# A change to a kernel

A Trainium2 kernel in raw Bass. Each change is traced through the code before it is run; then its result is given, and at the end why.

## The inputs

From the reference program:

~~~python
kernel_name = 'mk_early_fusion_d2_tok_img256_r4_02622d'
~~~

The reference program's inputs, by name, type and shape:

~~~text
x: float32 [8, 3, 64, 64]
txt: float32 [8, 77, 64]
L0_tok_ln1_g: float32 [192]
L0_tok_ln1_b: float32 [192]
L0_tok_W1: float32 [192, 64]
L0_tok_b1: float32 [64]
L0_tok_ln2_g: float32 [64]
L0_tok_ln2_b: float32 [64]
L0_tok_Wp1: float32 [64, 64]
L0_tok_bp1: float32 [64]
L0_tok_lnp_g: float32 [64]
L0_tok_lnp_b: float32 [64]
L0_tok_Wp2: float32 [64, 64]
L0_tok_bp2: float32 [64]
L0_attn_ln_g: float32 [64]
L0_attn_ln_b: float32 [64]
L0_attn_w_qkv: float32 [64, 768]
L0_attn_w_out: float32 [256, 64]
L0_attn_b_out: float32 [64]
L0_attn_res_kernel: float32 [8, 1, 33, 1]
L0_ffn_Wr: float32 [64, 8]
L0_ffn_br: float32 [8]
L0_ffn_ln_g: float32 [8, 64]
L0_ffn_ln_b: float32 [8, 64]
L0_ffn_W1: float32 [8, 64, 256]
L0_ffn_b1: float32 [8, 256]
L0_ffn_W2: float32 [8, 256, 64]
L0_ffn_b2: float32 [8, 64]
L1_attn_e: float32 [4, 512, 64]
L1_attn_p: float32 [512, 64]
L1_attn_ln_scale: float32 [64]
L1_attn_W_q: float32 [8, 64, 64]
L1_attn_W_k: float32 [8, 64, 64]
L1_attn_W_v: float32 [8, 64, 64]
L1_attn_W_o: float32 [64, 512]
L1_attn_gamma: float32 [1, 8, 1, 1]
L1_ffn_sW1: float32 [64, 64]
L1_ffn_sb1: float32 [64]
L1_ffn_sW2: float32 [64, 128]
L1_ffn_sb2: float32 [128]
L1_ffn_sW3: float32 [128, 64]
L1_ffn_sb3: float32 [64]
L1_ffn_eW1: float32 [4, 64, 128]
L1_ffn_eb1: float32 [4, 128]
L1_ffn_eW2: float32 [4, 128, 64]
L1_ffn_eb2: float32 [4, 64]
L1_ffn_eW3: float32 [4, 64, 64]
L1_ffn_eb3: float32 [4, 64]
L1_ffn_gW: float32 [64, 4]
L1_ffn_gb: float32 [4]
~~~

## The kernel

This version passes the check below. Parts that the changes do not touch are left out, as marked.

~~~python
from contextlib import ExitStack
import numpy as np
import concourse.bass as bass
from concourse import mybir
F32 = mybir.dt.float32
F32R = mybir.dt.float32r
ALU = mybir.AluOpType
ACT = mybir.ActivationFunctionType
AX = mybir.AxisListType
B = 8
D = 64
NI = 64
NX = 77
# ... lines 14 to 19 left out
NL = LM - ZL + 1
U = NI + NX + 1
UT = U // 2
KP = 96
UL = U + KP
H = 8
DH = 32
SC = DH ** -0.5
TAPS = 33
HALO = TAPS // 2
CW = 304
NP = 270
TT = 90
NT = 3
SW = NL + DH
# ... lines 35 to 37 left out
E0 = 8
# ... lines 39 to 41 left out
C_ID, C_CEN, C_AVG, C_AVP, C_D, C_NS, C_IOTA, C_EPS, C_EPS2, C_DV, C_KW, C_II, C_SEL = (
    0, 128, 192, 320, 448, 539, 571, 579, 580, 581, 582, 584, 648)
# ... lines 44 to 69 left out
V_FG, V_FB = 12, 20
V_W = 28
# ... lines 72 to 77 stand in the diff
    0, 16, 17, 21, 23, 31, 33, 41, 45, 111, 175, 431, 687, 943, 1071, 2095, 2099, 2100)
# ... lines 79 to 85 stand in the diff
LOOP4 = ["d_x", "d_q2", "d_q", "d_k", "d_qa", "d_ka", "d_sq", "d_v", "d_vm", "d_s", "d_cl", "d_e", "d_pv", "d_half", "d_res"]
LOOP5 = ["g_l1", "g_s1", "g_h1", "g_l2", "g_s2", "g_h2", "g_gate", "g_gb", "g_l3", "g_yg", "g_ga", "g_hf", "g_fin", "g_os", "g_put"]
def program(nc, xpatch, txt, w1, ln1, vec, mat, wide, const, out):
    with ExitStack() as ctx:
        def sb(name, shape, dt=F32):
            return ctx.enter_context(nc.sbuf_tensor(name, shape, dt))
        sems = {}
        def sem(name):
            if name not in sems:
                sems[name] = nc.alloc_semaphore(name=name)
            return sems[name]
# ... lines 97 to 99 left out
            nc.all_engine_barrier()
# ... lines 101 to 107 stand in the diff
        G1A = sb("G1A", [128, 2])
        G1B = sb("G1B", [D, 2])
        ident = CO[:, C_ID:C_ID + 128]
        NG = sb("NG", [128, H + 2])
# ... lines 112 to 120 left out
        def fs(name, shape, dt=F32):
            return first.enter_context(nc.sbuf_tensor(name, shape, dt))
# ... lines 123 to 141 left out
        def atb(name, i, o, n, k):
            return i * (2 * n) + (o * n + k + 1 + FREE.get(name, 0))
# ... lines 144 to 151 left out
        def need(eng, *waits):
            for name, value in waits:
                eng.wait_ge(sem(name), value)
            eng.wait_ge(s_load, 16)
# ... lines 156 to 167 left out
        def ln_act(act, tag, chunks, width, twice):
# ... lines 169 to 172 left out
            for p in range(chunks // 2):
                act.wait_ge(sem(tag + "_var"), p + 1)
                for n, t in enumerate(twice):
                    nc.scalar.activation(LST[:, p, n, 0:width], PS[:, 4 + p, 0:width],
                                         ACT.Sqrt, scale=1.0 + EPS if t else 1.0,
# ... lines 178 to 189 stand in the diff
                                                ALU.mult).then_inc(sem(tag + "_done"), 1)
        S = ExitStack()
        def ts(name, shape, dt=F32):
            return S.enter_context(nc.sbuf_tensor(name, shape, dt))
# ... lines 194 to 198 left out
        XQ1 = ts("XQ1", [D, 512])
# ... lines 200 to 205 stand in the diff
        LST = ts("LST", [128, 2, 2, 2 * U])
# ... lines 207 to 213 left out
        with nc.Block() as block:
            @block.sync
            def _(sp):
# ... lines 217 to 228 left out
                sp.dma_start(flat[D:128, 0:B * CW - 1], flat[0:D, 1:B * CW]).then_inc(sem("seq_shift"), 16)
                sp.wait_ge(sem("seq_shift"), 16)
            @block.scalar
# ... lines 232 to 238 stand in the diff
                act.wait_ge(sem("p_var"), 1)
                nc.scalar.activation(XS[:, :], PS[:, 1, :], ACT.Sqrt, bias=col(CO, C_EPS)).then_inc(sem("p_std"), 1)
# ... lines 241 to 258 left out
            def _(pool):
# ... lines 260 to 266 left out
                for t in range(2):
                    wo = WI[:, X_WO + t * D:X_WO + (t + 1) * D].unsqueeze(1).broadcast_to([128, TAPS, D])
                    kd = WI[:, X_KD + t * TAPS:X_KD + (t + 1) * TAPS].unsqueeze(2).broadcast_to([128, TAPS, D])
# ... lines 270 to 284 stand in the diff
                    pool.wait_ge(sem("w_high"), k + 1)
                    nc.gpsimd.tensor_tensor(WL[:, y:y + n], w, WH[:, y:y + n], ALU.subtract
# ... lines 287 to 293 left out
            def _(pe):
# ... lines 295 to 308 left out
                pe.wait_ge(sem("mats"), 16)
                nc.tensor.matmul(PS[0:D, 3, :], MA[0:D, W_P1:W_P1 + D], TN[:, :], start=True, stop=True).then_inc(sem("tok2"), 1)
                ln_pe(pe, "tp", half_tk, (sem("tok2_b"), 1), 2, TS // 2)
                pe.wait_ge(sem("silu"), 1)
# ... lines 313 to 323 stand in the diff
# ... lines 324 to 326 left out
                    for t in range(2):
                        last = nc.tensor.matmul(PS[:, TAP_BANKS[c % 3], 0:w], WI[:, X_WVT + t * 128:X_WVT + (t + 1) * 128],
# ... lines 329 to 335 stand in the diff
            def _(dve):
                v = nc.vector
                dve.wait_ge(sem("p_mean"), 1)
                v.tensor_tensor(XC0[:, :], XA0[:, :], PS[:, 0, :], ALU.subtract).then_inc(sem("p_cent"), 1)
                v.tensor_tensor(XC1[:, :], XA1[:, :], PS[0:D, 0, :], ALU.subtract).then_inc(sem("p_cent"), 1)
# ... lines 341 to 386 left out
                v.tensor_scalar(NG[:, :], WI[:, X_GAM:X_GAM + H + 2], -1.0, None, ALU.mult)
                v.tensor_tensor(FB1[:, :], PS[:, 3, 0:2 * E0], WI[:, X_B1:X_B1 + 2 * E0], ALU.add).then_inc(sem("fb1"), 1)
# ... lines 389 to 406 stand in the diff
# ... lines 407 to 453 left out
            def _(dve):
# ... lines 455 to 478 left out
                with dve.Fori(0, B // 2) as i:
                    for o in range(2):
                        need(dve, ("n_cs", at(i, 2, o + 1)))
                        sums = PS[0:NL, 4 + 2 * o:6 + 2 * o, 0:4 * NL].rearrange("p q (k n) -> p q k n", k=4)
                        top = MX2[:, o, :].rearrange("p (q k) -> p q k", k=4)
                        v.tensor_reduce(top, sums[:, :, :, 1:NL], AX.X, ALU.max).then_inc(sem("n_c1"), 1)
                        need(dve, ("n_c1", at(i, 2, o + 1)))
                        v.scalar_tensor_tensor(out=CM[:, bass.ds(i * 2 + o, 1), :].rearrange("p a (q k) -> p q (a k)", k=4),
                                               in0=sums[:, :, :, 0], scalar=1.0 / ROOT, in1=top,
                                               op0=ALU.mult, op1=ALU.max).then_inc(sem("n_cm"), 1)
                dve.wait_ge(sem("n_cm"), B + 2)
                v.tensor_reduce(MX2[:, 0, 0:1], CM[:, :, :], AX.XY, ALU.max).then_inc(sem("n_top"), 1)
                dve.wait_ge(sem("n_top"), 1)
                v.reciprocal(RC[:, :], MX2[:, 0, 0:1]).then_inc(sem("n_rc"), 1)
# ... lines 493 to 529 stand in the diff
                started(sp, LOOP2)
                sp.sem_inc(sem("f_started"), 1)
            @block.tensor
            def _(pe):
                def front(i, o, k):
# ... lines 535 to 549 left out
                    elif k in (2, 3):
                        for u in (2 * k - 4, 2 * k - 3):
# ... lines 552 to 554 left out
# ... lines 555 to 568 stand in the diff
                                             QM[:, u // 2, u % 2 * UT:(u % 2 + 1) * UT], KM[:, u // 2, :, U:UL],
# ... lines 570 to 577 stand in the diff
                                need(pe, ("f_p3", atb("f_p3", i, o, 4, 1)))
# ... lines 579 to 603 left out
                def taps(j0, j1):
                    for j in range(j0, j1):
# ... lines 606 to 619 stand in the diff
# ... lines 620 to 636 left out
                            if TAPS_AT[k]:
                                if j == 0:
# ... lines 639 to 648 stand in the diff
                    for t in range(2):
# ... lines 650 to 653 left out
                        last = nc.tensor.matmul(PS[0:D, 3, COPIES * NI:N], wo, OO[:, t, NI:NI + NX],
# ... lines 655 to 663 stand in the diff
                def front(i, o, k):
                    a = o % 2
                    if k == 0:
# ... lines 667 to 670 left out
                        for r in (2, 3):
# ... lines 672 to 680 stand in the diff
                            nc.scalar.activation(E1_[:, :, :, :], E1_[:, :, :, :], ACT.Exp, scale=SC).then_inc(sem("f_e1"), 1)
                        for u in (2 * k - 12, 2 * k - 11):
                            need(act, ("f_t3", atb("f_t3", i, o, 4, u + 1)))
                            nc.scalar.copy(P3[0:UT, 2 * u:2 * u + 2, :, :].rearrange("p g t n -> p (g t n)"),
                                           PS[0:UT, (u + 2) % 3, 0:4 * KP]).then_inc(sem("f_p3"), 1)
# ... lines 686 to 691 left out
                def body(i, o, ahead):
# ... lines 693 to 707 left out
# ... lines 708 to 716 stand in the diff
            @block.gpsimd
            def _(pool):
# ... lines 719 to 725 left out
                                              ).then_inc(sem("f_as"), 1)
# ... lines 727 to 731 left out
                def body(i, o, ahead):
# ... lines 733 to 737 left out
                    for it in range(ITERS):
                        c0 = NL if it == ITERS - 1 else 0
                        for q in range(2):
                            need(pool, ("f_ta", atb("f_ta", i, o, HALVES, 2 * it + q + 1)))
                            nc.gpsimd.tensor_tensor(TD[:, 4 * q:4 * q + 4, c0:SW], ST[0:NL, 4 * q:4 * q + 4, c0:SW],
                                                    TA[0:NL, 4 * q:4 * q + 4, c0:SW], ALU.subtract).then_inc(sem("f_td"), 1)
# ... lines 744 to 750 stand in the diff
            @block.vector
            def _(dve):
                v = nc.vector
                def front(i, o, k):
                    a = o % 2
                    if k == 0:
                        need(dve, ("f_pk", atb("f_pk", i, o, 1, 1)))
                        for r in (0, 1):
                            rows = slice(32 * r, 32 * r + 32)
# ... lines 760 to 765 left out
                                        ALU.mult).then_inc(sem("f_vu"), 1)
                    elif k in (2, 3):
                        for u in (2 * k - 4, 2 * k - 3):
                            s3 = PS[0:NL, u % 3, 0:2 * U].rearrange("p (g n) -> p g n", g=2)
                            top = M3[:, 2 * u:2 * u + 2]
# ... lines 771 to 778 stand in the diff
                            need(dve, ("f_s1", atb("f_s1", i, o, 4, u + 1)))
                            v.tensor_reduce(M1[:, u, :], s1, AX.X, ALU.max).then_inc(sem("f_mm1"), 1)
# ... lines 781 to 783 left out
                                            ALU.subtract).then_inc(sem("f_sub1"), 1)
                    elif k == 6:
                        e1 = E1_[:, :, :, :].rearrange("p h t n -> p (h t) n")
                        need(dve, ("f_e1", atb("f_e1", i, o, 1, 1)))
                        v.tensor_reduce(Z1[:, 0, :], e1, AX.X, ALU.add).then_inc(sem("f_z1"), 1)
                        need(dve, ("f_z1", atb("f_z1", i, o, 3, 1)))
                        v.scalar_tensor_tensor(out=Z1[:, 1, :], in0=e1[:, :, 0], scalar=float(ZL - 1), in1=Z1[:, 0, :],
                                               op0=ALU.mult, op1=ALU.add).then_inc(sem("f_z1"), 1)
                    elif k == 7:
                        e1 = E1_[:, :, :, :].rearrange("p h t n -> p (h t) n")
# ... lines 794 to 818 stand in the diff
# ... lines 819 to 846 left out
# ... lines 847 to 855 stand in the diff
                batches(dve, body)
# ... lines 857 to 860 left out
        XR = sb("XR", [D, B, NP])
        XN = sb("XN", [D, B, NP])
# ... lines 863 to 866 left out
        def router_pe(pe, tag, weights, n, ready):
            pe.wait_ge(*ready)
            for k in range(B * NT):
                last = nc.tensor.matmul(PS[0:TT, 0, k * n:(k + 1) * n], XR[:, k // NT, k % NT * TT:(k % NT + 1) * TT],
                                        weights, start=True, stop=True)
            last.then_inc(sem(tag + "_logit"), 1)
        def router_turn(pe, tag, n):
            pe.wait_ge(sem(tag + "_w"), 1)
            for k in range(B * NT):
# ... lines 876 to 889 left out
        def router_dve(dve, tag, bias, n, gates):
            v = nc.vector
            K = B * NT
            steps = [0]
            def step(ins):
                ins.then_inc(sem(tag + "_step"), 1)
                steps[0] += 1
                dve.wait_ge(sem(tag + "_step"), steps[0])
            wide = lambda x: x.unsqueeze(2).broadcast_to([TT, K, n])
            iota = CO[0:TT, C_IOTA:C_IOTA + n].unsqueeze(1).broadcast_to([TT, K, n])
            L, D_, T, O1, O2 = (x[:, :, 0:n] for x in (RL, RD, RT, R1, R2))
            dve.wait_ge(sem(tag + "_logit"), 1)
            step(v.tensor_tensor(L, PS[0:TT, 0, 0:K * n].rearrange("p (k n) -> p k n", n=n),
                                 bias.unsqueeze(1).broadcast_to([TT, K, n]), ALU.add))
            step(v.tensor_reduce(RM[:, 0, :], L, AX.X, ALU.max))
            v.tensor_tensor(D_, L, wide(RM[:, 0, :]), ALU.subtract).then_inc(sem(tag + "_sub"), 1)
            top = RM[:, 0, :]
            for k, hot in enumerate((O1, O2)):
# ... lines 908 to 932 left out
        def split_pool(pool, tag, src, done):
            for c in range(NCH):
                pool.wait_ge(sem(tag + "_done"), done(c))
                nc.gpsimd.tensor_copy(chunk(XM, c), chunk(src, c)).then_inc(sem(tag + "_high"), 1)
                pool.wait_ge(sem(tag + "_high"), c + 1)
                nc.gpsimd.tensor_tensor(XM[D:128, :, :].rearrange("p b n -> p (b n)")[:, CH * c:CH * (c + 1)],
                                        chunk(src, c), chunk(XM, c), ALU.subtract).then_inc(sem(tag + "_low"), 1)
                pool.wait_ge(sem(tag + "_low"), c + 1)
        RL, RD, RT, R1, R2, RE = (sb(n, [TT, B * NT, E0]) for n in ("RL", "RD", "RT", "R1", "R2", "RE"))
        RM = sb("RM", [TT, 3, B * NT])
        CH = 360
        NCH = B * NP // CH
# ... lines 945 to 949 left out
                def _(pe):
                    for c in range(NCH):
                        nc.tensor.matmul(PS[0:D, c, 0:CH], CO[:, C_II:C_II + D], chunk(t, c, 128),
                                         start=True, stop=True).then_inc(sem("halves"), 1)
                @block.vector
                def _(dve):
                    for c in range(NCH):
                        dve.wait_ge(sem("halves"), c + 1)
                        nc.vector.tensor_tensor(chunk(HT, c), PS[0:D, c, 0:CH], chunk(HT, c), ALU.add)
            phase_over()
        with nc.Block() as block:
# ... lines 961 to 967 stand in the diff
                nc.gpsimd.memset(WT[:, :, :].bitcast(F32), 0.0).then_inc(sem("clear"), 1)
# ... lines 969 to 975 stand in the diff
                act.wait_ge(sem("clear"), 1)
                router_act(act, "r", E0, False)
            @block.vector
            def _(dve):
                ln_dve(dve, "b", NCH, CH, [lambda c: chunk(XR, c), lambda c: chunk(XN, c)])
                router_dve(dve, "r", WI[0:TT, X_BR:X_BR + E0], E0, False)
        phase_over()
        S = ExitStack()
# ... lines 984 to 992 left out
            def _(sp):
                started(sp, LOOP3)
                sp.sem_inc(sem("m_y"), PAIRS)
                sp.sem_inc(sem("m_started"), 1)
# ... lines 997 to 1026 left out
            def _(act):
                warm(ACT.Gelu)
                with act.Fori(0, B) as i:
                    for j in range(2 * E0):
                        need(act, ("m_h", at(i, 2 * E0, j + 1)), ("m_y", y_at(i, j // 4 + 1 - PAIRS)))
                        nc.scalar.activation(GE[:, j, :], PS[:, j % AHEAD, 0:NP], ACT.Gelu, bias=FB1[:, j:j + 1]
                                             ).then_inc(sem("m_g"), 1)
            @block.vector
            def _(dve):
                v = nc.vector
                with dve.Fori(0, B) as i:
                    for q in range(PAIRS):
                        need(dve, ("m_w", at(i, PAIRS, q + 1)))
                        v.tensor_copy(WB[:, q % 2, :], PS[:, 6 + q % 2, 0:NP]).then_inc(sem("m_wb"), 1)
                        need(dve, ("m_wb", at(i, PAIRS, q + 1)), ("m_y", y_at(i, q + 1)), ("m_s", at(i, 3, 0 if q < 2 else 1)))
                        v.scalar_tensor_tensor(out=YW[:, q, :], in0=PS[:, 4 + q % 2, 0:NP],
                                               scalar=WI[:, X_B2 + q:X_B2 + q + 1], in1=WB[:, q % 2, :],
                                               op0=ALU.add, op1=ALU.mult).then_inc(sem("m_yw"), 1)
            @block.gpsimd
            def _(pool):
                with pool.Fori(0, B) as i:
                    for o in range(2):
                        need(pool, ("m_yw", at(i, PAIRS, 2 * o + 2)), ("m_s", at(i, 3, 0)))
                        nc.gpsimd.tensor_tensor(YS[:, o, :], YW[:, 2 * o, :], YW[:, 2 * o + 1, :], ALU.add
                                                ).then_inc(sem("m_s"), 1)
                    need(pool, ("m_s", at(i, 3, 2)))
                    nc.gpsimd.tensor_tensor(YA[:, i, :], YS[:, 0, :], YS[:, 1, :], ALU.add).then_inc(sem("m_s"), 1)
        phase_over()
        add_halves(YA)
        S.close()
        with nc.Block() as block:
            @block.tensor
            def _(pe):
                ln_pe(pe, "c", lambda c: chunk(HT, c, KP), (s_load, 16), NCH, CH)
            @block.scalar
            def _(act):
                ln_act(act, "c", NCH, CH, [True])
                for c in range(NCH):
                    act.wait_ge(sem("c_done"), c + 1)
                    nc.scalar.copy(chunk(XM, c), chunk(XN, c)).then_inc(sem("c_high"), 1)
            @block.vector
            def _(dve):
                ln_dve(dve, "c", NCH, CH, [lambda c: chunk(XN, c)])
                for c in range(NCH):
                    dve.wait_ge(sem("c_high"), c + 1)
                    nc.vector.tensor_tensor(XM[D:128, :, :].rearrange("p b n -> p (b n)")[:, CH * c:CH * (c + 1)],
                                            chunk(XN, c), chunk(XM, c), ALU.subtract)
        phase_over()
        S = ExitStack()
        NK = 288
        XK = ts("XK", [128, NK], F32R)
        QR = ts("QR", [128, 2, H, NP])
        KA = ts("KA", [128, 2, H, NK])
        SQ = ts("SQ", [128, 4, NK])
        K2 = ts("K2", [128, 2, 2 * H + 2])
        VM = ts("VM", [128, 2, 2, H * D])
        VR = ts("VR", [128, 2, 2, D])
        CL = ts("CL", [128, 3, 2, NP])
        EX = ts("EX", [128, 3, 2, NP])
        UN = H + 1
        PAIRS = H // 2
        VT0, VT1, VLAST = PAIRS, PAIRS + 1, PAIRS + 2
        with nc.Block() as block:
            @block.sync
            def _(sp):
                started(sp, LOOP4)
                for name, count in FREE.items():
                    sp.sem_inc(sem(name), count)
                sp.sem_inc(sem("d_started"), 1)
            @block.gpsimd
            def _(pool):
                for k, (rows, value) in enumerate(((XK[:, :].bitcast(F32), 0.0), (KA[D:128, :, :, :], 0.25))):
                    nc.gpsimd.memset(rows, value).then_inc(sem("d_ones"), 1)
                    pool.wait_ge(sem("d_ones"), k + 1)
                pool.wait_ge(sem("d_started"), 1)
                def batch(i, o):
                    a = o % 2
                    need(pool, ("d_v", atb("d_v", i, o, 3, 0)), ("d_q2", atb("d_q2", i, o, PAIRS, 0)))
                    nc.gpsimd.tensor_copy(XK[:, 0:N], XM[:, bass.ds(i * 2 + o, 1), 0:N].rearrange("p a n -> p (a n)")
# ... lines 1106 to 1114 left out
            def _(pe):
# ... lines 1116 to 1166 left out
                def body(i, o, ahead):
                    for u in range(UN):
# ... lines 1169 to 1179 left out
                            scores(i, o + 1, u + 2 - UN)
                        if ahead:
                            front(i, o + 1, u)
                pe.wait_ge(sem("d_started"), 1)
                pe.wait_ge(sem("d_ones"), 2)
                for s in range(VLAST + 1):
                    front(0, 0, s)
                for u in range(2):
                    scores(0, 0, u)
# ... lines 1189 to 1212 left out
                def body(i, o, ahead):
                    for u in range(UN):
                        if u + 1 < UN:
                            exps(i, o, u + 1)
                        elif ahead:
                            exps(i, o + 1, 0)
                        if ahead:
                            front(i, o + 1, u)
# ... lines 1221 to 1279 left out
            def _(pe):
                ln_pe(pe, "d", lambda c: chunk(HT, c, KP), (s_load, 16), NCH, CH)
                router_pe(pe, "g", MA[0:D, W_G:W_G + E1], E1, (sem("d_done"), NCH))
                router_turn(pe, "g", E1)
            @block.gpsimd
            def _(pool):
                split_pool(pool, "d", XR, lambda c: c + 1)
            @block.scalar
            def _(act):
                ln_act(act, "d", NCH, CH, [False])
                router_act(act, "g", E1, True)
            @block.vector
            def _(dve):
                ln_dve(dve, "d", NCH, CH, [lambda c: chunk(XR, c)])
                router_dve(dve, "g", WI[0:TT, X_GB:X_GB + E1], E1, True)
        phase_over()
        S = ExitStack()
# ... lines 1297 to 1307 left out
            def _(sp):
                started(sp, LOOP5)
                sp.sem_inc(sem("g_started"), 1)
                with sp.Fori(0, B) as i:
                    need(sp, ("g_os", at(i, 1, 1)))
                    sp.dma_start(out[bass.ds(i, 1), 0:2 * TT, :].rearrange("b (t p) d -> p (b t) d", p=TT),
                                 OS[:, 0:2, :]).then_inc(sem("g_put"), 16)
                    sp.dma_start(out[bass.ds(i, 1), 2 * TT:N, :].rearrange("b p d -> p (b d)"), OS[0:N - 2 * TT, 2, :]
                                 ).then_inc(sem("g_put"), 16)
                sp.wait_ge(sem("g_put"), 32 * B + 1)
# ... lines 1318 to 1458 left out
    mat = np.concatenate([
        a["L0_tok_Wp1"], a["L0_tok_Wp2"], w_qkv, a["L0_ffn_Wr"], a["L1_ffn_gW"], a["L1_ffn_sW1"], a["L1_ffn_sW2"],
        side(a["L1_ffn_eW1"]), side(a["L1_attn_W_q"]), side(a["L1_attn_W_k"]),
        side(a["L1_attn_W_v"].transpose(0, 2, 1)),
        a["L1_attn_W_o"].reshape(D, H, D).transpose(2, 1, 0).reshape(D, H * D),
        side(a["L0_ffn_W1"])], 1)
    rows = lambda r: np.broadcast_to(r[None, :], (128, r.shape[0]))
# ... lines 1466 to 1489 left out
~~~

## The check

Each version is built for the chip and then run in the instruction-level simulator with its race detector on. The run must end, and the outputs must be finite and agree with the reference within bounds. A version can fail by a data race, a semaphore race, a deadlock, NaN or inf, wrong values, a read of memory that it has not written, or a refusal by the build. The simulator fills memory that was never written with NaN and refuses most reads of bytes that still belong to an earlier tile.

## Change 1, to the kernel above

~~~diff
--- before.py
+++ after.py
@@ -72,6 +72,7 @@
 W_P1, W_P2, W_QKV, W_R, W_G, W_S1, W_S2, W_E1, W_Q, W_K, W_VT, W_OT, W_F1 = (
     0, 64, 128, 896, 904, 908, 972, 1100, 1612, 2124, 2636, 3148, 3660)
 W_W = 3660 + E0 * EH
+M_Q, M_VT, M_OT, M_F1 = W_Q - W_E1, W_VT - W_E1, W_OT - W_E1, W_F1 - W_E1
 Y_S1, Y_S2, Y_E1, Y_Q, Y_K, Y_F1, Y_VO = 0, 64, 192, 704, 1216, 1728, 1728 + E0 * EH
 Y_W = Y_VO + H * D
 X_B1, X_SB2, X_EB1, X_EB2, X_GAM, X_GAR, X_BR, X_GB, X_KD, X_S3, X_E2, X_E3, X_WVT, X_WO, X_F2, X_B2, X_SB3, X_EB3 = (
@@ -79,7 +80,7 @@
 X_W = 2102
 LOOP1 = ["n_proj", "n_qk", "n_score", "n_max", "n_sub", "n_exp", "n_z", "n_e0", "n_a", "n_cs", "n_c1", "n_cm"]
 LOOP2 = ["f_x", "f_xw", "f_as", "f_pq", "f_pk", "f_v", "f_s3", "f_s1", "f_t3", "f_w", "f_t1", "f_q", "f_ka", "f_kd",
-         "f_vu", "f_m3", "f_sub3", "f_mm1", "f_sub1", "f_e3", "f_e1", "f_p3", "f_z3", "f_r3", "f_w0", "f_z1", "f_e10",
+         "f_vu", "f_m3", "f_nm3", "f_mm1", "f_sub1", "f_e3", "f_e1", "f_p3", "f_z3", "f_r3", "f_w0", "f_z1", "f_e10",
          "f_p1", "f_pt", "f_m0", "f_y0", "f_m1", "f_m2", "f_ta", "f_tx", "f_td", "f_st", "f_u", "f_o", "f_oo", "f_out",
          "f_hx", "f_res"]
 LOOP3 = ["m_h", "m_g", "m_w", "m_wb", "m_y", "m_yw", "m_s"]
@@ -101,7 +102,7 @@
         PS = ctx.enter_context(nc.psum_tensor("PS", [128, 8, 512], F32))
         CO = sb("CO", [128, C_W])
         VE = sb("VE", [128, V_W])
-        MA = sb("MA", [128, W_W])
+        MA = sb("MA", [128, W_E1])
         WI = sb("WI", [128, X_W])
         W1A = sb("W1A", [128, D])
         W1B = sb("W1B", [D, D])
@@ -178,12 +179,12 @@
                                          bias=col(CO, C_EPS2 if t else C_EPS)).then_inc(sem(tag + "_rooted"), 1)
         def ln_dve(dve, tag, chunks, width, outs):
             k = len(outs)
-            for p in range(chunks // 2):
-                for n, dst in enumerate(outs):
+            for n, dst in enumerate(outs):
+                for p in range(chunks // 2):
                     dve.wait_ge(sem(tag + "_rooted"), p * k + n + 1)
                     nc.vector.reciprocal(LST[:, p, n, 0:width],
                                          LST[:, p, n, 0:width]).then_inc(sem(tag + "_inv"), 1)
-                    dve.wait_ge(sem(tag + "_inv"), p * k + n + 1)
+                    dve.wait_ge(sem(tag + "_inv"), n * (chunks // 2) + p + 1)
                     for o in range(2):
                         half = slice(o * D, (o + 1) * D)
                         nc.vector.tensor_tensor(dst(2 * p + o), PS[half, p, 0:width], LST[half, p, n, 0:width],
@@ -200,6 +201,7 @@
         XS = ts("XS", [128, 512])
         TK = ts("TK", [KP, 512])
         TN = ts("TN", [D, 512])
+        MB = ts("MB", [128, W_W - W_E1])
         MF = ts("MF", [128, E0 * EH])
         WVO = ts("WVO", [128, H, D])
         LSQ = ts("LSQ", [128, 2, 2 * U])
@@ -232,7 +234,8 @@
             def _(act):
                 act.wait_ge(sem("patches"), 48)
                 act.dma_start(WI[:, :], wide).then_inc(sem("wides"), 16)
-                act.dma_start(MA[:, :], mat).then_inc(sem("mats"), 16)
+                act.dma_start(MA[:, :], mat[:, 0:W_E1]).then_inc(sem("mats"), 16)
+                act.dma_start(MB[:, :], mat[:, W_E1:W_W]).then_inc(sem("more_mats"), 16)
                 act.wait_ge(sem("p_cent"), 2)
                 nc.scalar.activation(XQ0[:, :], XC0[:, :], ACT.Square)
                 nc.scalar.activation(XQ1[:, :], XC1[:, :], ACT.Square).then_inc(sem("p_sq"), 1)
@@ -270,15 +273,16 @@
                     nc.gpsimd.tensor_tensor(WOK[:, t, 0:TAPS * D].rearrange("p (k o) -> p k o", o=D),
                                             wo, kd, ALU.mult).then_inc(sem("wok"), 1)
                 pool.wait_ge(sem("mats"), 16)
+                pool.wait_ge(sem("more_mats"), 16)
                 pool.wait_ge(s_load, 16 * 7)
                 nc.gpsimd.tensor_copy(SEL[:, :], CO[:, C_SEL:C_SEL + E0 // 2 * 128])
                 for o in range(0, 2 * E0, 4):
                     nc.gpsimd.tensor_tensor(MF[:, o * 128:(o + 4) * 128].rearrange("p (e n) -> p e n", e=2),
-                                            MA[:, W_F1 + o * 128:W_F1 + (o + 4) * 128].rearrange("p (e n) -> p e n", e=2), VE[:, V_FG + o // 2:V_FG + o // 2 + 2].unsqueeze(2)
+                                            MB[:, M_F1 + o * 128:M_F1 + (o + 4) * 128].rearrange("p (e n) -> p e n", e=2), VE[:, V_FG + o // 2:V_FG + o // 2 + 2].unsqueeze(2)
                                             .broadcast_to([128, 2, EH]), ALU.mult)
-                nc.gpsimd.tensor_scalar(MA[:, W_Q:W_Q + 2 * H * D], MA[:, W_Q:W_Q + 2 * H * D],
+                nc.gpsimd.tensor_scalar(MB[:, M_Q:M_Q + 2 * H * D], MB[:, M_Q:M_Q + 2 * H * D],
                                         VE[:, V_LS:V_LS + 1], None, ALU.mult).then_inc(sem("wqk"), 1)
-                for k, (y, w, n) in enumerate(((Y_S1, MA[:, W_S1:W_S1 + Y_Q], Y_Q), (Y_Q, MA[:, W_Q:W_Q + Y_F1 - Y_Q], Y_F1 - Y_Q),
+                for k, (y, w, n) in enumerate(((Y_S1, MA[:, W_S1:W_E1], Y_E1), (Y_E1, MB[:, 0:Y_F1 - Y_E1], Y_F1 - Y_E1),
                                                (Y_F1, MF[:, :], E0 * EH))):
                     pool.wait_ge(sem("wqk"), 1 + k)
                     nc.gpsimd.tensor_copy(WH[:, y:y + n], w).then_inc(sem("w_high"), 1)
@@ -313,11 +317,12 @@
                 nc.tensor.matmul(PS[0:D, 4, :], MA[0:D, W_P2:W_P2 + D], TN[:, :], start=True, stop=True).then_inc(sem("tok3"), 1)
                 ln_pe(pe, "a", lambda c: HU[:, 2 * c:2 * c + 2, :].rearrange("p b n -> p (b n)"), (sem("stream"), 1), 4, 2 * U)
                 pe.wait_ge(sem("a_rooted"), 4)
+                pe.wait_ge(sem("more_mats"), 16)
                 for h in range(H):
                     for o in range(2):
                         last = nc.tensor.matmul(PS[o * D:(o + 1) * D, 5, h * D:(h + 1) * D],
-                                                MA[0:D, W_VT + h * D:W_VT + (h + 1) * D],
-                                                MA[0:D, W_OT + h * D:W_OT + (h + 1) * D], start=True, stop=True)
+                                                MB[0:D, M_VT + h * D:M_VT + (h + 1) * D],
+                                                MB[0:D, M_OT + h * D:M_OT + (h + 1) * D], start=True, stop=True)
                 last.then_inc(sem("wvo_mm"), 1)
                 pe.wait_ge(sem("wok"), 2)
                 for c in range(5):
@@ -329,7 +334,7 @@
                                                 WOK[:, t, c * 512:c * 512 + w], start=t == 0, stop=t == 1)
                     last.then_inc(sem("tap_mm"), 1)
                 for j in range(2 * E0):
-                    last = nc.tensor.matmul(PS[:, 3, j:j + 1], MA[0:D, W_F1 + j * 128:W_F1 + (j + 1) * 128],
+                    last = nc.tensor.matmul(PS[:, 3, j:j + 1], MB[0:D, M_F1 + j * 128:M_F1 + (j + 1) * 128],
                                             VE[0:D, V_FB + j // 2:V_FB + j // 2 + 1], start=True, stop=True)
                 last.then_inc(sem("fb1_mm"), 1)
             @block.vector
@@ -389,18 +394,49 @@
         phase_over()
         S.close()
         S = ExitStack()
-        QL = ts("QL", [128, 4, KP])
-        DD = ts("DD", [NL, H, NL])
-        EE = ts("EE", [NL, H, NL])
-        MX = ts("MX", [NL, H])
-        MX2 = ts("MX2", [NL, 2, H])
-        ZZ = ts("ZZ", [NL, 4, H])
+        XS = ts("XS_", [KP, UL])
+        XW = ts("XW", [128, CW])
+        QM = ts("QM", [128, 2, UL])
+        KM = ts("KM", [128, 2, 4, UL])
+        VU = ts("VU", [KP, 2, H * DH])
+        AS = ts("AS", [KP, 2, H, SW])
+        M3 = ts("M3", [NL, H])
+        E3 = ts("E3", [KP, H, U])
+        Z3 = ts("Z3", [NL, 4, H])
+        P3 = ts("P3", [KP, H, 2, KP])
+        M1 = ts("M1", [UT, 4, 4])
+        E1_ = ts("E1_", [UT, H, 2, NL])
+        P1 = ts("P1", [KP, 2 * H, NL])
+        Z1 = ts("Z1", [UT, 3, 2 * H])
+        PT = ts("PT", [KP, 2, H, U])
+        ST = ts("ST", [KP, H, SW])
+        TA = ts("TA", [KP, H, SW])
+        TX = ts("TX", [KP, H, SW])
+        TD = ts("TD", [NL, H, SW])
+        UU = ts("UU", [KP, H, DH])
+        OO = ts("OO", [128, 2, U])
+        pads = [AS[D:KP, :, :, :]] + [x[D:KP, :, :] for x in (E3, P1, ST, TA, TX, UU)] + [
+            P3[D:KP, :, :, :], VU[D:KP, :, :], PT[D:KP, :, :, :], KM[:, :, :, :]]
+        short = ExitStack()
+        def ss(name, shape):
+            return short.enter_context(nc.sbuf_tensor(name, shape, F32))
+        QL = ss("QL", [128, 4, KP])
+        DD = ss("DD", [NL, H, NL])
+        EE = ss("EE", [NL, H, NL])
+        MX = ss("MX", [NL, H])
+        MX2 = ss("MX2", [NL, 2, H])
+        ZZ = ss("ZZ", [NL, 4, H])
         with nc.Block() as block:
             @block.sync
             def _(sp):
                 started(sp, LOOP1)
                 sp.sem_inc(sem("n_cm"), 1)
                 sp.sem_inc(sem("n_started"), 1)
+            @block.gpsimd
+            def _(pool):
+                for k, pad in enumerate(pads):
+                    nc.gpsimd.memset(pad, 0.0).then_inc(sem("n_pad"), 1)
+                    pool.wait_ge(sem("n_pad"), k + 1)
             @block.tensor
             def _(pe):
                 def proj(i, o):
@@ -493,37 +529,12 @@
                 dve.wait_ge(sem("n_rc"), 1)
                 v.tensor_scalar(RCK[:, :], RC[:, :], (13.0 / 4.0) ** ITERS, None, ALU.mult)
         phase_over()
-        S.close()
-        S = ExitStack()
-        XS = ts("XS_", [KP, UL])
-        XW = ts("XW", [128, CW])
-        QM = ts("QM", [128, 2, UL])
-        KM = ts("KM", [128, 2, 4, UL])
-        VU = ts("VU", [KP, 2, H * DH])
-        AS = ts("AS", [KP, 2, H, SW])
-        M3 = ts("M3", [NL, H])
-        E3 = ts("E3", [KP, H, U])
-        Z3 = ts("Z3", [NL, 4, H])
-        P3 = ts("P3", [KP, H, 2, KP])
-        M1 = ts("M1", [UT, 4, 4])
-        E1_ = ts("E1_", [UT, H, 2, NL])
-        P1 = ts("P1", [KP, 2 * H, NL])
-        Z1 = ts("Z1", [UT, 3, 2 * H])
-        PT = ts("PT", [KP, 2, H, U])
-        ST = ts("ST", [KP, H, SW])
-        TA = ts("TA", [KP, H, SW])
-        TX = ts("TX", [KP, H, SW])
-        TD = ts("TD", [NL, H, SW])
-        UU = ts("UU", [KP, H, DH])
-        OO = ts("OO", [128, 2, U])
+        short.close()
         HALVES = 2 * ITERS
         TAPS_AT = (0, 3, 2, 2, 1, 1, 1, 1, 0, 4, 0, 2)
         assert sum(TAPS_AT) == HALO + 1
         heads4 = lambda x: x.rearrange("p (g n) -> p g n", g=4)
         SMALL = slice(NL, SW)
-        pads = [AS[D:KP, :, :, :]] + [x[D:KP, :, :] for x in (E3, P1, ST, TA, TX, UU)] + [
-            P3[D:KP, :, :, :], VU[D:KP, :, :], PT[D:KP, :, :, :], KM[:, :, :, :]]
-        PADS = len(pads)
         with nc.Block() as block:
             @block.sync
             def _(sp):
@@ -555,14 +566,14 @@
                             elif u == 2:
                                 need(pe, ("f_vu", atb("f_vu", i, o, 1, 1)))
                             elif u == 3:
-                                need(pe, ("f_sub3", atb("f_sub3", i, o, 4, 1)))
+                                need(pe, ("f_e3", atb("f_e3", i, o, 4, 1)))
                             nc.tensor.matmul(PS[0:KP, u % 3, 0:2 * U].rearrange("p (g n) -> p g n", g=2),
                                              QM[:, u // 2, U:UL], KM[:, u // 2, u % 2 * 2:u % 2 * 2 + 2, 0:U],
                                              start=True, stop=True).then_inc(sem("f_s3"), 1)
                     elif k in (4, 5):
                         for u in (2 * k - 8, 2 * k - 7):
                             if u < 3:
-                                need(pe, ("f_sub3", atb("f_sub3", i, o, 4, u + 2)))
+                                need(pe, ("f_e3", atb("f_e3", i, o, 4, u + 2)))
                             else:
                                 need(pe, ("f_sub1", atb("f_sub1", i, o, 4, 1)))
                             nc.tensor.matmul(PS[0:UT, (u + 1) % 3, 0:4 * KP].rearrange("p (g n) -> p g n", g=4),
@@ -570,8 +581,6 @@
                                              start=True, stop=True).then_inc(sem("f_s1"), 1)
                     elif k in (6, 7):
                         for u in (2 * k - 12, 2 * k - 11):
-                            if u == 0:
-                                need(pe, ("f_e3", atb("f_e3", i, o, 1, 1)))
                             if u < 3:
                                 need(pe, ("f_sub1", atb("f_sub1", i, o, 4, u + 2)))
                             else:
@@ -606,14 +615,15 @@
                         c = j % 2 * D
                         nc.tensor.matmul(PS[c:c + D, 3, 0:NP], TAP[:, j, :], XW[:, 2 * j:2 * j + NP],
                                          start=j < 2, stop=j == HALO - 1, skip_group_check=True)
-                def body(i, o, ahead):
+                def start(i, o):
+                    a = o % 2
+                    need(pe, ("f_as", atb("f_as", i, o, 1, 1)), ("f_w0", atb("f_w0", i, o, 1, 1)))
                     for q in range(2):
-                        if q == 0:
-                            need(pe, ("f_as", atb("f_as", i, o, 1, 1)), ("f_w0", atb("f_w0", i, o, 1, 1)))
                         for h in range(4 * q, 4 * q + 4):
                             last = nc.tensor.matmul(PS[0:NL, 4 + q, (h % 4) * SW:(h % 4 + 1) * SW],
-                                                    AS[:, o, h, 0:NL], AS[:, o, h, :], start=True, stop=True)
+                                                    AS[:, a, h, 0:NL], AS[:, a, h, :], start=True, stop=True)
                         last.then_inc(sem("f_m0"), 1)
+                def body(i, o, ahead):
                     j = 0
                     for it in range(ITERS):
                         for n in range(2):
@@ -639,10 +649,12 @@
                                     need(pe, ("f_xw", atb("f_xw", i, o, 1, 1)), ("f_res", atb("f_res", i, o, 1, 0)))
                                 taps(j, j + TAPS_AT[k])
                                 j += TAPS_AT[k]
+                    if ahead:
+                        start(i, o + 1)
                     need(pe, ("f_u", atb("f_u", i, o, 1, 1)), ("f_pt", atb("f_pt", i, o, 3, 3)))
                     for h in range(H):
                         r, hh = h % 4, h // 4
-                        last = nc.tensor.matmul(PS[32 * r:32 * r + 32, 4, hh * U:(hh + 1) * U], UU[:, h, :], PT[:, o, h, :],
+                        last = nc.tensor.matmul(PS[32 * r:32 * r + 32, 6, hh * U:(hh + 1) * U], UU[:, h, :], PT[:, o, h, :],
                                                 start=True, stop=True)
                     last.then_inc(sem("f_o"), 1)
                     need(pe, ("f_oo", atb("f_oo", i, o, 1, 1)))
@@ -655,9 +667,9 @@
                                                 start=False, stop=t == 1, skip_group_check=True)
                     last.then_inc(sem("f_out"), 1)
                 pe.wait_ge(sem("f_started"), 1)
-                pe.wait_ge(sem("f_pad"), PADS)
                 for k in range(HALVES):
                     front(0, 0, k)
+                start(0, 0)
                 batches(pe, body)
             @block.scalar
             def _(act):
@@ -672,9 +684,14 @@
                             rows = slice(32 * r, 32 * r + 32)
                             last = nc.scalar.copy(KM[rows, :, r, :], PS[rows, 1, 0:2 * UL].rearrange("p (j n) -> p j n", j=2))
                         last.then_inc(sem("f_ka"), 1)
-                    elif k == 4:
-                        need(act, ("f_sub3", atb("f_sub3", i, o, 4, 4)))
-                        nc.scalar.activation(E3[0:NL, :, :], E3[0:NL, :, :], ACT.Exp, scale=SC).then_inc(sem("f_e3"), 1)
+                    elif k in (2, 3):
+                        for u in (2 * k - 4, 2 * k - 3):
+                            need(act, ("f_nm3", atb("f_nm3", i, o, 4, u + 1)))
+                            for g in range(2):
+                                h = 2 * u + g
+                                last = nc.scalar.activation(E3[0:NL, h, :], PS[0:NL, u % 3, g * U:(g + 1) * U], ACT.Exp,
+                                                            scale=SC, bias=M3[:, h:h + 1], accum_out=Z3[:, 1, h:h + 1])
+                            last.then_inc(sem("f_e3"), 1)
                     elif k in (6, 7):
                         if k == 6:
                             need(act, ("f_sub1", atb("f_sub1", i, o, 4, 4)))
@@ -708,9 +725,8 @@
                     need(act, ("f_st", atb("f_st", i, o, HALVES, HALVES)))
                     nc.scalar.mul(UU[0:NL, :, :], ST[0:NL, :, SMALL], RCK[:, 0:1]).then_inc(sem("f_u"), 1)
                     need(act, ("f_o", atb("f_o", i, o, 1, 1)))
-                    nc.scalar.copy(OO[:, :, :], PS[:, 4, 0:2 * U].rearrange("p (t n) -> p t n", t=2)).then_inc(sem("f_oo"), 1)
+                    nc.scalar.copy(OO[:, :, :], PS[:, 6, 0:2 * U].rearrange("p (t n) -> p t n", t=2)).then_inc(sem("f_oo"), 1)
                 act.wait_ge(sem("f_started"), 1)
-                act.wait_ge(sem("f_pad"), PADS)
                 for k in range(HALVES):
                     front(0, 0, k)
                 batches(act, body)
@@ -744,7 +760,6 @@
                         if ahead and it:
                             front(i, o + 1, 2 * it)
                 pool.wait_ge(sem("f_started"), 1)
-                pool.wait_ge(sem("f_pad"), PADS)
                 for k in (0, 4, 8):
                     front(0, 0, k)
                 batches(pool, body)
@@ -771,8 +786,7 @@
                             need(dve, ("f_s3", atb("f_s3", i, o, 4, u + 1)))
                             v.tensor_reduce(top, s3, AX.X, ALU.max).then_inc(sem("f_m3"), 1)
                             need(dve, ("f_m3", atb("f_m3", i, o, 4, u + 1)))
-                            v.tensor_tensor(E3[0:NL, 2 * u:2 * u + 2, :], s3, top.unsqueeze(2).broadcast_to([NL, 2, U]),
-                                            ALU.subtract).then_inc(sem("f_sub3"), 1)
+                            v.tensor_scalar(top, top, -SC, None, ALU.mult).then_inc(sem("f_nm3"), 1)
                     elif k in (4, 5):
                         for u in (2 * k - 8, 2 * k - 7):
                             s1 = PS[0:UT, (u + 1) % 3, 0:4 * KP].rearrange("p (g n) -> p g n", g=4)[:, :, 0:NL]
@@ -794,25 +808,24 @@
                         need(dve, ("f_z1", atb("f_z1", i, o, 3, 2)))
                         v.reciprocal(Z1[:, 2, :], Z1[:, 1, :]).then_inc(sem("f_z1"), 1)
                         v.tensor_scalar(e1[:, :, 0], e1[:, :, 0], ROOT, None, ALU.mult).then_inc(sem("f_e10"), 1)
-                        need(dve, ("f_e3", atb("f_e3", i, o, 1, 1)))
+                        need(dve, ("f_e3", atb("f_e3", i, o, 4, 4)))
                         v.tensor_reduce(Z3[:, 0, :], E3[0:NL, :, 0:NI], AX.X, ALU.add).then_inc(sem("f_z3"), 1)
                     elif k == 8:
-                        v.tensor_reduce(Z3[:, 1, :], E3[0:NL, :, :], AX.X, ALU.add).then_inc(sem("f_z3"), 1)
-                        need(dve, ("f_z3", atb("f_z3", i, o, 5, 2)))
+                        need(dve, ("f_z3", atb("f_z3", i, o, 4, 1)))
                         v.scalar_tensor_tensor(out=Z3[:, 2, :], in0=Z3[:, 0, :], scalar=float(COPIES - 1), in1=Z3[:, 1, :],
                                                op0=ALU.mult, op1=ALU.add).then_inc(sem("f_z3"), 1)
-                        need(dve, ("f_z3", atb("f_z3", i, o, 5, 3)))
+                        need(dve, ("f_z3", atb("f_z3", i, o, 4, 2)))
                         v.scalar_tensor_tensor(out=Z3[:, 3, :], in0=E3[0:NL, :, U - 1], scalar=float(PAD - 1), in1=Z3[:, 2, :],
                                                op0=ALU.mult, op1=ALU.add).then_inc(sem("f_z3"), 1)
                     elif k == 9:
-                        need(dve, ("f_z3", atb("f_z3", i, o, 5, 4)))
+                        need(dve, ("f_z3", atb("f_z3", i, o, 4, 3)))
                         v.reciprocal(Z3[:, 0, :], Z3[:, 3, :]).then_inc(sem("f_z3"), 1)
-                        need(dve, ("f_z3", atb("f_z3", i, o, 5, 5)))
-                        v.tensor_scalar(Z3[:, 1, :], Z3[:, 0, :], CO[0:NL, C_DV:C_DV + 1], None, ALU.mult
+                        need(dve, ("f_z3", atb("f_z3", i, o, 4, 4)))
+                        v.tensor_scalar(Z3[:, 2, :], Z3[:, 0, :], CO[0:NL, C_DV:C_DV + 1], None, ALU.mult
                                         ).then_inc(sem("f_r3"), 1)
                         need(dve, ("f_w", atb("f_w", i, o, 1, 1)), ("f_r3", atb("f_r3", i, o, 1, 1)))
                         v.tensor_tensor(AS[0:NL, a, :, SMALL], PS[0:NL, 0, 0:H * DH].rearrange("p (g n) -> p g n", g=H),
-                                        Z3[:, 1, :].unsqueeze(2).broadcast_to([NL, H, DH]), ALU.mult).then_inc(sem("f_w0"), 1)
+                                        Z3[:, 2, :].unsqueeze(2).broadcast_to([NL, H, DH]), ALU.mult).then_inc(sem("f_w0"), 1)
                 def body(i, o, ahead):
                     kappa = 1.0
                     for it in range(ITERS):
@@ -847,9 +860,6 @@
                     need(dve, ("f_hx", atb("f_hx", i, o, 2, 2)))
                     v.tensor_tensor(flat(HT[0:D, b, 0:N]), PS[D:128, 3, 0:N], flat(HT[0:D, b, 0:N]), ALU.add
                                     ).then_inc(sem("f_res"), 1)
-                for pad in pads:
-                    v.memset(pad, 0.0).then_inc(sem("f_pad"), 1)
-                dve.wait_ge(sem("f_pad"), PADS)
                 dve.wait_ge(sem("f_started"), 1)
                 for k in range(HALVES):
                     front(0, 0, k)
@@ -961,7 +971,7 @@
             @block.tensor
             def _(pe):
                 ln_pe(pe, "b", lambda c: chunk(HT, c, KP), (s_load, 16), NCH, CH)
-                router_pe(pe, "r", MA[0:D, W_R:W_R + E0], E0, (sem("b_done"), 2 * NCH))
+                router_pe(pe, "r", MA[0:D, W_R:W_R + E0], E0, (sem("b_done"), NCH))
                 router_turn(pe, "r", E0)
             @block.gpsimd
             def _(pool):
@@ -969,7 +979,7 @@
                 pool.wait_ge(sem("clear"), 1)
                 nc.gpsimd.memset(XM[:, B, :].bitcast(F32), 0.0).then_inc(sem("clear"), 1)
                 pool.wait_ge(sem("clear"), 2)
-                split_pool(pool, "b", XN, lambda c: 4 * (c // 2) + 2 + c % 2 + 1)
+                split_pool(pool, "b", XN, lambda c: NCH + c + 1)
             @block.scalar
             def _(act):
                 ln_act(act, "b", NCH, CH, [False, True])
~~~

### Trace

1. The diff in order.
 - Constants: M_Q=512, M_VT=1536, M_OT=2048, M_F1=2560. LOOP2 replaces `f_sub3` with `f_nm3`.
 - MA shrinks to 1100 columns. MB, in S, takes the remaining columns under `more_mats`.
 - `ln_dve` loops outs outside and pairs inside, with a new `_inv` count.
 - WH/WL split at Y_E1=192. WVO and FB1 matmuls read MB.
 - Loop-2 buffers are allocated before loop 1, with `short` on top. Pads are memset by GpSimd under `n_pad`.
 - E3 is computed by ScalarE from PSUM with bias M3 and accumulator Z3[:,1]. `f_z3` goes from 5 to 4 steps.
 - `start(i,o+1)` is hoisted before the output matmuls, which move to bank 6.
 - Router "r" waits `b_done` NCH instead of 2*NCH. `split_pool` waits NCH+c+1.

2. MA/MB offsets. W_S1:W_E1 is 908:1100, 192 columns, equal to Y_E1. MB 0:1536 covers E1, Q and K and lands at Y 192:1728. The scaling covers MB 512:1536, exactly Q and K. VT, OT and F1 sit at 2636-1100, 3148-1100 and 3660-1100. The indices agree.

3. Who writes MB before it is read? ScalarE's third DMA does, raising `more_mats` by 16. Pool waits for it before the MF product, and PE waits before WVO and later reads F1. Pool writes only Q/K columns while PE reads VT, OT and F1, so they are disjoint. Later printed readers of MA use W_R=896 and W_G=904, below 1100. Closed on the printed lines.

4. Space. In phase 1, MA plus MB hold the old 5708 columns. In loop 1 the loop-2 set is now also live, but during loop 2's own life MA has lost 4608 columns, 18432 bytes. C_D's width of 91 suggests NL=91; `short` is then about 1536+2912+2912+224=7584 bytes. The new peak of loop-1 plus loop-2 buffers is below the former loop-2 peak by about 10 KiB.

5. Pads. The memsets start at partition 64 with 32 rows, and KM is whole. Pool waits `n_pad` k+1 after each, and `phase_over()` separates them from loop 2. Removing `f_pad` therefore drops no needed order. FP32 memsets into SBUF are legal on GpSimd.

6. E3 path, u=0..3. s3 banks are 0,1,2,0. Could u=3 overwrite bank 0 before u=0 is read? It waits `f_e3` 1, raised after both exps of u=0. s1 u=0 uses bank 1 and waits 2; u=1 uses bank 2 and waits 3; u=2 uses bank 0 and waits 4. DVE turns M3 into -SC*max after `f_m3` u+1, and ScalarE waits `f_nm3` u+1. The exp with scale SC and that bias is exp(SC*(s-max)). A [91,1] bias and accumulator are legal operands. Both are consistent.

7. Z3. Z3[:,1] is complete at `f_e3` 4, which DVE waits for at k=7. `f_z3` increments are: row 0 sum, row 2, row 3, reciprocal, so 4, with waits 1, 2, 3, 4. The product goes to row 2 and AS reads row 2 after `f_r3`. The next batch's accumulation into row 1 follows a later DVE `f_nm3`, after the old reads in DVE program order. Correct.

8. `start(i, o+1)` waits `f_as` and `f_w0` of the next batch and writes banks 4 and 5 from AS[:, a]. With o=1 the index a is 0, so the slot is valid. The waits covering the last readers of banks 4 and 5 are in left-out body lines, so this place stays undecided.

9. `ln_dve`, tag "b": chunks=NCH=2160/360=6, k=2. ScalarE's `b_rooted` runs (p0,n0)=1, (p0,n1)=2, (p1,n0)=3 up to 6. DVE now runs n=0 with p=0,1,2 on rooted 1,3,5, then n=1 on 2,4,6. `_inv` is n*3+p+1, from 1 to 6, matching. `b_done` reaches 6 when XR is complete, and 7..12 follow for XN chunks 0..5. `split_pool` waits 6+c+1, which matches those. The data counts of both consumers are right.

10. Does `b_done` at 6 also free what `router_pe` writes? Its target is `PS[0:TT, 0, k * n:(k + 1) * n]`, bank 0, partitions 0..89, columns 0..191 (24 matmuls of n=8). `ln_dve` multiplies from `PS[half, p, 0:width]`. For n=1, p=0 this is bank 0, partitions 0..63 and then 64..127, columns 0..359. That read comes after the increment to 6, since n=1 follows all of n=0.

11. Run by hand. After `b_done`=6, PE leaves `pe.wait_ge(*ready)` and starts matmuls into bank 0. DVE at that moment does the reciprocal of LST[:,0,1], waits `b_inv` 4, then reads bank 0 for XN chunk 0 (done 7) and chunk 1 (done 8). PE waits for neither 7 nor 8, and DVE waits for nothing from the router before those reads. The former 2*NCH wait of 12 covered them. PE queue order orders only PE. The Trainium skill's PSUM page says a TensorE write and a VectorE read of one bank and quadrant at once is a collision, and that PSUM must be guarded by bank. Here the bytes overlap too, so even the address-level order is missing.

12. Could another line close it? The first matmul needs only XR, MA and `b_done`, and `router_pe` is printed whole up to its increment. `r_logit` orders only what follows it. Tag "d" has one output, so its NCH wait covers all reads. Tag "c" has no router. Tag "a" consumers are left out.

13. Weighing. Splits, pads, E3 and Z3 hold. The router's early start leaves DVE's second pass over bank 0 unordered with PE's logits on every schedule. XN could also take overwritten values, but the detector meets the unordered access first. The forecast is a data race in the router phase.

Verdict before the run: it fails with a data race (chance of passing: 4 in 100).

### Result

The version failed with a data race.

~~~text
PsumBankConflict: PSUM bank conflict (core 0): DVE READ(PS) and the earlier PE WRITE(PS) both use PSUM bank 0, partitions 0-31, and nothing orders them: the earlier instruction is PE instruction #1760 and engine DVE is only synchronized with PE instructions through #1743.
Prior Instruction I-3721 :  PE Matmult out=[dt.float32@PS_set+128:[[4096, 90], [1, 8]]] in=[dt.float32@MA_set+896:[[1100, 64], [1, 8]], dt.float32@XR_set+1440:[[2160, 64], [1, 90]]] start_tensor_calc=True stop_tensor_calc=True tile_size=(64, 128) tile_position=(0, 0) 
Current Instruction I-3836 : DVE TensorTensor wait:S[b_inv]>=4 out=[dt.float32@XN_set:[[2160, 64], [1, 360]]] in=[dt.float32@PS_set:[[4096, 64], [1, 360]], dt.float32@LSTb_set+360:[[2160, 64], [1, 360]]] op=AluOpType.mult  update:S[b_done]++1
~~~

## Trying a fix

Steps 10 and 11 found this fault. I-3721 at `PS_set+128` is logit matmul k=16; I-3836, waiting `b_inv` 4 with `LSTb_set+360`, makes XN chunk 0. Bank 0 is free only at `b_done` NCH + 2, so PE must wait for that; step 12 clears tag "d".

~~~diff
--- before.py
+++ after.py
@@ -972,5 +972,5 @@
             def _(pe):
                 ln_pe(pe, "b", lambda c: chunk(HT, c, KP), (s_load, 16), NCH, CH)
-                router_pe(pe, "r", MA[0:D, W_R:W_R + E0], E0, (sem("b_done"), NCH))
+                router_pe(pe, "r", MA[0:D, W_R:W_R + E0], E0, (sem("b_done"), NCH + 2))
                 router_turn(pe, "r", E0)
             @block.gpsimd
~~~

Counts 7 and 8 come from DVE's last two printed reads of bank 0, so waiting for 8 orders the logits after both. The remaining normalisation reads use banks 1 and 2, which the logits never touch. DVE reaches 12 without the router, so no deadlock arises. `router_turn` waits `r_w`, likely later than every such read. The remaining risk is a fault in later phases or in the values, which the stop hid. Chance of passing: 90 in 100.

The patched version passed the check.

The run confirms that waiting for the two bank 0 multiplies of XN cures the reported race; the patched version was not run on a chip. The patch keeps the interchange and gives up only the logits' start before those multiplies. Restoring `2 * NCH` would cure it too, giving up more overlap. One forecast phrase, "last two printed reads of bank 0", is false: `router_dve` later reads `PS[0:TT, 0, 0:K * n]`, behind `r_logit`. The `router_turn` remark guessed at left-out lines.

## Why change 1 failed

The deciding rule comes from the Trainium skill's PSUM page: accesses by two engines to one bank and quadrant must be ordered, even where the data that the consumer reads is complete. Before the change, the wait for `2 * NCH` put every `ln_dve` read ahead of the first logit. The page reports status 1004 and wrong read data for such a collision. A logit that lands before DVE's read also replaces centred values that XN still needs, even if the two accesses never coincide. So a run on the chip could give wrong values or end with that status; none was made.

The trace in hindsight. Steps 10 and 11 decided it, because they followed the bank after its data count was met. Step 9's data counts hold as well, but they settle only what the consumers read. Step 8 stayed open because the waits for banks 4 and 5 are left out; the failing run passed that phase without a report, and the patched version leaves it untouched and passes. Step 4 inferred NL=91 from C_D's width; with it, `short` is 7584 bytes and the saving is 18432 - 7584 = 10848 bytes. Step 12 left the consumers of tag "a" open for want of lines, and the pass brings no objection there either.

To carry over. When a loop interchange lets a consumer start on a lower semaphore count, check that count against the PSUM bank the consumer overwrites as well as the data it reads: the producer may still have to read that bank for a later output.
